# A change to a kernel

A Trainium2 kernel in raw Bass. Each change is traced through the code before it is run; then its result is given, and at the end why.

## The inputs

From the reference program:

~~~python
kernel_name = 'mk_lm_tower_d4_tok_ids512_r4_7ccc0a'
~~~

The reference program's inputs, by name, type and shape:

~~~text
x: int32 [8, 512]
L0_tok_conv_w: float32 [128, 8000, 3]
L0_attn_W_q: float32 [128, 128]
L0_attn_W_k: float32 [128, 128]
L0_attn_W_v: float32 [512, 128]
L0_attn_W_out: float32 [128, 512]
L0_ffn_gfc1_w: float32 [128, 128]
L0_ffn_gfc1_b: float32 [128]
L0_ffn_gfc2_w: float32 [8, 128]
L0_ffn_gfc2_b: float32 [8]
L0_ffn_W1: float32 [512, 128]
L0_ffn_b1: float32 [512]
L0_ffn_W2: float32 [128, 512]
L0_ffn_b2: float32 [128]
L0_ffn_ln_g: float32 [128]
L0_ffn_ln_b: float32 [128]
L0_ffn_tv_W1: float32 [8, 512, 128]
L0_ffn_tv_b1: float32 [8, 512]
L0_ffn_tv_W2: float32 [8, 128, 512]
L0_ffn_tv_b2: float32 [8, 128]
L0_ffn_tv_ln_g: float32 [8, 128]
L0_ffn_tv_ln_b: float32 [8, 128]
L1_attn_W_Q: float32 [128, 128]
L1_attn_W_K: float32 [128, 128]
L1_attn_W_V: float32 [128, 128]
L1_attn_W_G: float32 [128, 128]
L1_attn_W_O: float32 [128, 128]
L1_attn_gn_weight: float32 [128]
L1_attn_gn_bias: float32 [128]
L1_ffn_gate_weight: float32 [1, 128, 8]
L1_ffn_experts: float32 [8, 128, 128]
L2_attn_Wx: float32 [128, 64]
L2_attn_Wt: float32 [128, 64]
L2_attn_bt: float32 [64]
L2_attn_Wa: float32 [64, 1]
L2_attn_ba: float32 [1]
L2_ffn_router_w: float32 [8, 128]
L2_ffn_w_gate: float32 [8, 128, 256]
L2_ffn_w_up: float32 [8, 128, 256]
L2_ffn_w_down: float32 [8, 256, 128]
L3_attn_W: float32 [384, 128]
L3_attn_b: float32 [384]
L3_ffn_gate_w: float32 [64, 128]
L3_ffn_w1: float32 [64, 128, 64]
L3_ffn_w3: float32 [64, 128, 64]
L3_ffn_w2: float32 [64, 64, 128]
L3_ffn_sw1: float32 [128, 128]
L3_ffn_sw3: float32 [128, 128]
L3_ffn_sw2: float32 [128, 128]
~~~

## The kernel

This version passes the check below. Parts that the changes do not touch are left out, as marked.

~~~python
import numpy as np
import concourse.bass as bass
from concourse import mybir
from contextlib import ExitStack
F32 = mybir.dt.float32
I32 = mybir.dt.int32
U32 = mybir.dt.uint32
ALU = mybir.AluOpType
ACT = mybir.ActivationFunctionType
AX = mybir.AxisListType
P = 128
B, T, D = 8, 512, 128
NC_ = T // P
NT = B * NC_
NH = 8
# ... lines 16 to 37 left out
        self.sem = ctx.semaphore(name)
        self.per = per
    def at(self, i, k):
        return i * self.per + k
def shape_constants():
# ... lines 43 to 48 left out
    out = {
        "ident": np.eye(P),
        "prev": shift, "prev_edge": edge,
        "next": shift.T, "next_edge": edge.T,
# ... lines 53 to 136 left out
def conv_attention_and_modulated_ffn(ctx, nc, m):
# ... lines 138 to 142 left out
    loads = [(n, *m.load(m.ctx, n)) for n in ("ident", "prev", "prev_edge", "next", "next_edge")]
# ... lines 144 to 210 left out
    with nc.Block() as block:
# ... lines 212 to 257 left out
        def _(dve):
# ... lines 259 to 395 left out
            def scaled(i):
# ... lines 397 to 461 left out
            scaled(0)
# ... lines 463 to 467 left out
            scaled(1)
            output(2)
            inputs(3)
            scaled(2)
            output(3)
            scaled(3)
# ... lines 474 to 559 left out
        def _(pe):
            def conv(b):
# ... lines 562 to 569 left out
                nc.tensor.matmul(out[:, :, :], w["next"][:, :], g[:, :, 2 * D:3 * D], start=False, stop=True).then_inc(summed.sem, 1)
# ... lines 571 to 799 left out
            merge(1, 0)
            merge(1, 1)
            turn_g(PAIRS - 1)
            down(0)
            gate_g(PAIRS - 1)
            hidden(1)
            gates(1)
            biases(1)
            merge(2, 0)
            merge(2, 1)
            down(1)
            hidden(2)
            merge(3, 0)
            merge(3, 1)
            down(2)
            hidden(3)
            down(3)
            pe.wait_ge(f_sb.sem, f_sb.at(PAIRS - 1, 8))
            for s in S:
                pe.wait_ge(norm_r.ready.sem, s + 1)
                for c in range(NC_):
                    last = nc.tensor.transpose(m.bank[s][:, c * P:(c + 1) * P], XN[s][:, c, :], w["ident"][:, :])
                last.then_inc(rt_ps.sem, 1)
            for n in ("r_wq", "r_wk", "r_wg"):
                pe.wait_ge(m.loaded[n], 16)
            for s in S:
                pe.wait_ge(rt_sb.sem, s + 1)
                nc.tensor.matmul(m.bank[s][:, :], w["r_wq"][:, :], XT[s][:, :], start=True, stop=True)
            for s in S:
                nc.tensor.matmul(m.bank[2 + s][:, :], w["r_wk"][:, :], XT[s][:, :], start=True, stop=True)
            for s in S:
                pe.wait_ge(r_sb.sem, r_sb.at(PAIRS - 1, s + 1))
                nc.tensor.matmul(m.bank[6 + s][:, :], w["r_wg"][:, :], XT[s][:, :], start=True, stop=True)
def retention_and_balanced_experts(ctx, nc, m):
    S = range(2)
    sig = lambda name, per: Signal(ctx, nc, "re_" + name, per)
    w = m.w
    ahead = [(n, *m.load(m.ctx, n)) for n in ("a_wx", "a_wt", "a_bt", "a_wa", "a_ba")]
    late = [(n, *m.load(ctx, n)) for n in ("r_wo",
                                           "gate_w", "experts", "later_expert")]
    XN, XT, KT, KTOK = m.XN, m.XT, m.t512b, m.KTOK
    G, TH = [m.t512c[s][:, 0, :] for s in S], [m.t512c[s][:, 1, :] for s in S]
    A = [m.big[:, s * 8 * T:(s + 1) * 8 * T].rearrange("p (u c a t) -> p u c a t", u=8, c=2, a=2) for s in S]
    VP = [[m.big[:, (16 + 2 * s + par) * T:(17 + 2 * s + par) * T].rearrange("p (c n) -> p c n", c=NC_) for par in range(2)] for s in S]
    V = [m.big[:, (20 + s) * T:(21 + s) * T].rearrange("p (c n) -> p c n", c=NC_) for s in S]
    Y, SQ = [m.big[:, (22 + s) * T:(23 + s) * T] for s in S], [m.ST[s][:, 1, :] for s in S]
    ST = [m.ST[s][:, 0, :] for s in S]
    QPS = [[m.KM[s][:, 2 - 2 * k:4 - 2 * k, :].rearrange("p b t -> p (b t)") for s in S] for k in range(2)]
    QP = lambda i, s: QPS[i % 2][s]
    by_par = lambda v: v.rearrange("p (c a t) -> p c a t", c=NC_, a=2)
    by_c = lambda v: v.rearrange("p (c t) -> p c t", c=NC_)
    wv = ctx.sb("re_wv", [P, P])
    gvar = ctx.sb("re_gvar", [P, 2 * NC_ * NH])
    ready_for = ctx.sb("re_ready", [P, 2])
    norm = Norm(ctx, nc, m, "re")
    wv_ps, wv_sb, zeroed = sig("wv_ps", 0), sig("wv_sb", 0), sig("zeroed", 0)
    xt_ps, xt_sb, q_ps, q_sb, k_ps, k_sb = sig("xt_ps", 2), sig("xt_sb", 2), sig("q_ps", 2), sig("q_sb", 2), sig("k_ps", 2), sig("k_sb", 2)
    g_ps, g_sb, v_ps, v_sb, kt_ps, kt_sb = sig("g_ps", 2), sig("g_sb", 2), sig("v_ps", 2), sig("v_sb", 2), sig("kt_ps", 2), sig("kt_sb", 2)
    st_ps, st_sb, sc_ps, a_sb, av_ps = sig("st_ps", 6), sig("st_sb", 6), sig("sc_ps", 8), sig("a_sb", 16), sig("av_ps", 2)
    sq_sb, y_sb, var_ps, var_sb, root, rstd, wide_ps = (sig("sq_sb", 2), sig("y_sb", 2), sig("var_ps", 2), sig("var_sb", 2), sig("root", 1),
                                                        sig("rstd", 1), sig("wide_ps", 2))
    spread = sig("spread", 2)
    gn_sb, sum_sb, th_sb, z_sb, y_ps, h_sb = sig("gn_sb", 2), sig("sum_sb", 2), sig("th_sb", 2), sig("z_sb", 2), sig("y_ps", 2), sig("h_sb", 2)
    NS = NC_ - 1
    QB, KB, TB, OB = m.bank[0:2], m.bank[2:4], m.bank[6:8], m.bank[4:6]
    UNITS = [(s, half, pair) for s in S for half in range(2) for pair in range(2)]
    score_bank = lambda u, x: m.bank[2 * (u % 2) + x]
    N8 = NC_ * NH
# ... lines 868 to 874 stand in the diff
    WT = [ctx.sb(f"be_weights{h}", [P, NC_ * HE]) for h in range(HALVES)]
    colsum, rowsum = ctx.sb("be_colsum", [P, HE]), ctx.sb("be_rowsum", [P, NC_ * HB])
    m8 = ctx.sb("be_m8", [HE, 8, 8])
    few = ctx.sb("be_few", [HE, 2])
    GT, WK0, WK1, SEL, EQ, PRE = (m.KM[0][:, 2 + n, :] for n in range(6))
    WK = (WK0, WK1)
    YW = [m.KM[1][:, 2 + n, :].rearrange("p (e d) -> p e d", d=D) for n in range(4)]
    norm_b = Norm(ctx, nc, m, "be", slots=(2, 3))
    sig = lambda name, per=0: Signal(ctx, nc, "be_" + name, per)
    xb_ps, xb_sb, lg_ps, lg_sb = sig("xb_ps", 2), sig("xb_sb", 2), sig("lg_ps", 2), sig("lg_sb", 2)
    col_ps, sink_sb, one_sb, rest_zero = sig("col_ps", 1), sig("sink_sb", 6), sig("one_sb"), sig("rest_zero")
    gt_ps, pick, sel_sb, later_ps, w_in, w_ps, w_sb = (sig(n, 1) for n in ("gt_ps", "pick", "sel_sb", "later_ps", "w_in", "w_ps", "w_sb"))
# ... lines 887 to 893 stand in the diff
    axt_ps, axt_sb, kq_ps, kq_sb = sig("xt_ps"), sig("xt_sb"), sig("kq_ps"), sig("kq_sb")
    AB = m.bank[2:4]
    o = NT * (D + 1)
    KU0, QU0 = m.big[:, o:o + T], m.big[:, o + PAIRS * T:o + PAIRS * T + T]
    weight = lambda n, e: WT[n // TILES][:, n % NC_ * HE + n // NC_ % HB * E + e:n % NC_ * HE + n // NC_ % HB * E + e + 1]
    by_cb = lambda h: G8[h][:, :].rearrange("p (c b e) -> p c b e", c=NC_, b=HB)
    with nc.Block() as block:
        @block.sync
        def _(sp):
            for _, t, sem, src in late + ahead:
                sp.dma_start(t[:, :], src).then_inc(sem, 16)
        @block.gpsimd
        def _(pool):
            for s in S:
                for par in range(2):
                    nc.gpsimd.memset(VP[s][par][:, :, :], 0.0).then_inc(zeroed.sem, 1)
            pool.wait_ge(zeroed.sem, 4)
            nc.gpsimd.memset(SEL, 0.0).then_inc(rest_zero.sem, 1)
            norm.gpsimd(pool, 0)
            norm.gpsimd(pool, 1)
            norm_b.gpsimd(pool, 0)
            norm.gpsimd(pool, 2)
            norm_b.gpsimd(pool, 1)
# ... lines 917 to 923 stand in the diff
                pool.wait_ge(scaled.sem, scaled.at(n, 1))
                nc.gpsimd.tensor_tensor(y[:, 0:2, :], y[:, 0:2, :], y[:, 2:4, :], ALU.add).then_inc(four_sb.sem, 1)
                pool.wait_ge(four_sb.sem, four_sb.at(n, 1))
                nc.gpsimd.tensor_tensor(y[:, 0, :], y[:, 0, :], y[:, 1, :], ALU.add).then_inc(two_sb.sem, 1)
                pool.wait_ge(two_sb.sem, two_sb.at(n, 1))
                pool.wait_ge(acc[n % 2].sem, acc[n % 2].at(n // 2, 4))
                nc.gpsimd.tensor_tensor(h, h, y[:, 0, :], ALU.add).then_inc(out_sb.sem, 1)
            pool.wait_ge(out_sb.sem, out_sb.at(HALVES * TILES - 1, 1))
        @block.vector
        def _(dve):
            def front(i):
                for s in S:
                    if i:
                        dve.wait_ge(q_ps.sem, q_ps.at(i - 1, s + 1))
                    for par in range(2):
                        last = nc.vector.tensor_tensor(by_par(QP(i, s))[:, :, par, :], by_c(QB[s][:, :]), by_c(w[f"decay_q{par}"][:, :]), ALU.mult)
                    last.then_inc(q_sb.sem, 1)
                for s in S:
                    if i:
                        dve.wait_ge(k_ps.sem, k_ps.at(i - 1, s + 1))
                    nc.vector.tensor_tensor(KT[s][:, :], KB[s][:, :], w["decay_k"][:, :], ALU.mult).then_inc(k_sb.sem, 1)
            def states(i, c):
                for s in S:
                    dve.wait_ge(st_ps.sem, st_ps.at(i, 2 * c + s + 1))
                    nc.vector.tensor_tensor(ST[s][:, c * P:(c + 1) * P], TB[s][:, 0:P], w["same_head"][:, :], ALU.mult).then_inc(st_sb.sem, 1)
            def front_norm(i):
                norm.vector_stats(dve, i - 1, norm.pair(i))
                norm.vector_aggr(dve, i - 1)
            def normed(i, s):
                dve.wait_ge(wide_ps.sem, wide_ps.at(i, s + 1))
                nc.vector.tensor_tensor(Y[s], Y[s], OB[s][:, :], ALU.mult).then_inc(gn_sb.sem, 1)
            def gated(i):
                for s in S:
                    dve.wait_ge(gn_sb.sem, gn_sb.at(i, s + 1))
                    dve.wait_ge(g_sb.sem, g_sb.at(i, s + 1))
                    nc.vector.tensor_tensor(Y[s], Y[s], G[s], ALU.add).then_inc(sum_sb.sem, 1)
            def activated(i):
                for s in S:
                    dve.wait_ge(th_sb.sem, th_sb.at(i, s + 1))
                    nc.vector.scalar_tensor_tensor(TH[s], TH[s], 1.0, Y[s], ALU.add, ALU.mult).then_inc(z_sb.sem, 1)
            def residual(i):
                hs = norm.pair(i)
                for s in S:
                    dve.wait_ge(y_ps.sem, y_ps.at(i, s + 1))
                    nc.vector.scalar_tensor_tensor(hs[s], OB[s][:, :].rearrange("p (c d) -> p c d", c=NC_), 0.5, hs[s],
                                                   ALU.mult, ALU.add).then_inc(h_sb.sem, 1)
            def masks(i, us):
                for u in us:
                    s, half, pair = UNITS[u]
                    dve.wait_ge(sc_ps.sem, sc_ps.at(i, u + 1))
                    for x in range(2):
                        nc.vector.tensor_tensor(A[s][:, 2 * (2 * pair + x) + half, :, :, :].rearrange("p c a t -> p (c a) t"),
                                                score_bank(u, x)[:, :].rearrange("p (n t) -> p n t", n=4),
                                                w["causal"][:, :].rearrange("p (o t) -> p o t", o=1).broadcast_to([P, 4, P]),
                                                ALU.mult).then_inc(a_sb.sem, 1)
            def gate_stats(i):
                dve.wait_ge(h_sb.sem, h_sb.at(i, 2))
                norm_b.vector_stats(dve, i, norm.pair(i))
                norm_b.vector_aggr(dve, i)
            def gate_scale(i):
                if i:
                    dve.wait_ge(xb_ps.sem, xb_ps.at(i - 1, 2))
                norm_b.vector_scale(dve, i, norm.pair(i), XB)
            def gate_norm(i):
                gate_stats(i)
                gate_scale(i)
            def gate_logits(i):
                for s in S:
# ... lines 992 to 1049 left out
            def summed(n, e):
# ... lines 1051 to 1054 left out
                else:
                    dve.wait_ge(acc[n % 2].sem, acc[n % 2].at(n // 2, e))
                nc.vector.scalar_tensor_tensor(h, m.bank[E_B(n)[0]][:, e * D:(e + 1) * D], weight(n, e), h, ALU.mult, ALU.add).then_inc(acc[n % 2].sem, 1)
# ... lines 1058 to 1060 left out
            front_norm(1)
            for c in range(NS):
                states(0, c)
            for i in range(PAIRS):
                last = i + 1 == PAIRS
                masks(i, (0,))
                if i:
                    activated(i - 1)
                if last:
                    residual(i - 1)
                    for u in range(len(UNITS)):
                        if u:
                            masks(i, (u,))
                        for part in range(6):
                            balance(0, u, part)
                    ranked(0, 0)
                    ranked(0, 1)
                else:
                    masks(i, (1, 2))
                    if i:
                        residual(i - 1)
                    masks(i, (3,))
                    if i:
                        gate_stats(i - 1)
                    masks(i, (4,))
                    norm.vector_scale(dve, i, norm.pair(i + 1), XN)
                    masks(i, (5,))
                    if i:
                        gate_scale(i - 1)
                    masks(i, (6, 7))
                    front(i + 1)
                    if i + 2 < PAIRS:
                        front_norm(i + 2)
                for s in S:
                    dve.wait_ge(var_ps.sem, var_ps.at(i, s + 1))
                    nc.vector.tensor_scalar(gvar[:, s * N8:(s + 1) * N8], OB[s][:, 0:N8], 1.0 / DH, LN_EPS, ALU.mult, ALU.add).then_inc(var_sb.sem, 1)
                if last:
                    ranked(0, 2)
                elif i:
                    gate_logits(i - 1)
                dve.wait_ge(root.sem, root.at(i, 1))
                nc.vector.reciprocal(gvar[:, :], gvar[:, :]).then_inc(rstd.sem, 1)
                dve.wait_ge(rstd.sem, rstd.at(i, 1))
                for s in S:
                    nc.vector.tensor_copy(SQ[s].rearrange("p (n o) -> p n o", o=DH),
                                          gvar[:, s * N8:(s + 1) * N8].rearrange("p (n o) -> p n o", o=1).broadcast_to([P, N8, DH])).then_inc(spread.sem, 1)
                if last:
                    ranked(0, 3)
                    ranked(0, 4)
                    for s in S:
                        normed(i, s)
                    gated(i)
                    ranked(0, 5)
                    activated(i)
                    ranked(0, 6)
                    ranked(0, 7)
                    residual(i)
                else:
                    states(i + 1, 0)
                    normed(i, 0)
                    states(i + 1, 1)
                    normed(i, 1)
                    states(i + 1, 2)
                    gated(i)
            gate_norm(PAIRS - 2)
            selected(0)
            gate_norm(PAIRS - 1)
            gate_logits(PAIRS - 2)
# ... lines 1129 to 1135 stand in the diff
            for k in range(ITERS):
                for part in range(6):
                    balance(1, k, part)
                    if k + 1 < ITERS:
                        some(SUMS_AT_PART[part])
                    elif part == 1:
                        dve.wait_ge(out_sb.sem, out_sb.at(2 * NC_ - 1, 1))
                        norm_a.vector_stats(dve, 0, norm.pair(0))
                    elif part == 4:
# ... lines 1145 to 1157 stand in the diff
                    summed(n + 1, e)
            for k in range(2):
                dve.wait_ge(acc[k].sem, acc[k].at(TILES - 1, 4))
        @block.scalar
        def _(act):
            half_of = lambda v, par: v.rearrange("p c (g a k) -> p (c g) a k", a=2, k=DH)[:, :, par, :]
            def turned(i):
                for s in S:
                    act.wait_ge(xt_ps.sem, xt_ps.at(i - 1, s + 1))
                    nc.scalar.copy(XT[s][:, :], TB[s][:, :]).then_inc(xt_sb.sem, 1)
            def gates(i):
                for s in S:
                    if i:
                        act.wait_ge(g_ps.sem, g_ps.at(i - 1, s + 1))
                        act.wait_ge(sum_sb.sem, sum_sb.at(i - 1, s + 1))
                    nc.scalar.activation(G[s], TB[s][:, :], ACT.Identity, bias=w["gn"][:, 1:2]).then_inc(g_sb.sem, 1)
            def squares(i, s):
                act.wait_ge(av_ps.sem, av_ps.at(i, s + 1))
                nc.scalar.activation(SQ[s], OB[s][:, :], ACT.Square).then_inc(sq_sb.sem, 1)
                nc.scalar.activation(Y[s], OB[s][:, :], ACT.Copy, scale=w["gn"][:, 0:1]).then_inc(y_sb.sem, 1)
            def values(i):
                for s in S:
                    act.wait_ge(kt_ps.sem, kt_ps.at(i, s + 1))
                    nc.scalar.copy(KTOK[s][:, :, :], KB[s][:, 0:NS * P].rearrange("p (c k) -> p c k", c=NS)).then_inc(kt_sb.sem, 1)
                for s in S:
                    act.wait_ge(v_ps.sem, v_ps.at(i, s + 1))
                    v = by_c(QB[s][:, :])
                    for par in range(2):
                        nc.scalar.copy(half_of(VP[s][par][:, :, :], par), half_of(v, par))
                    nc.scalar.copy(V[s][:, :, :], v).then_inc(v_sb.sem, 1)
            def turned_b(i):
                for s in S:
                    act.wait_ge(xb_ps.sem, xb_ps.at(i, s + 1))
                    nc.scalar.copy(xta[:, (2 * i + s) * T:(2 * i + s + 1) * T], TB[s][:, :]).then_inc(xb_sb.sem, 1)
            def scale(n):
                act.wait_ge(e_ps.sem, e_ps.at(n, 1))
                if n >= 4:
                    act.wait_ge(out_sb.sem, out_sb.at(n - 4, 1))
                for e in range(4):
                    last = nc.scalar.activation(YW[n % 4][:, e, :], m.bank[E_B(n)[1]][:, e * D:(e + 1) * D], ACT.Copy, scale=weight(n, 4 + e))
                last.then_inc(scaled.sem, 1)
            act.wait_ge(wv_ps.sem, 1)
            nc.scalar.copy(wv[:, :], m.bank[5][:, 0:P]).then_inc(wv_sb.sem, 1)
            act.wait_ge(m.loaded["gn"], 16)
            act.wait_ge(zeroed.sem, 4)
            gates(0)
            values(0)
            for i in range(PAIRS):
                if i:
                    gates(i)
                squares(i, 0)
                if i + 1 < PAIRS:
                    turned(i + 1)
                    if i:
                        turned_b(i - 1)
                squares(i, 1)
                nc.scalar.activation(ready_for[:, 0:1], m.zeros[:, 0:1], ACT.Sqrt)
                act.wait_ge(var_sb.sem, var_sb.at(i, 2))
                nc.scalar.activation(gvar[:, :], gvar[:, :], ACT.Sqrt).then_inc(root.sem, 1)
                if i + 1 < PAIRS:
                    values(i + 1)
                nc.scalar.activation(ready_for[:, 1:2], m.zeros[:, 0:1], ACT.Tanh)
                for s in S:
                    act.wait_ge(sum_sb.sem, sum_sb.at(i, s + 1))
                    nc.scalar.activation(TH[s], Y[s], ACT.Tanh, scale=0.5).then_inc(th_sb.sem, 1)
            turned_b(PAIRS - 2)
# ... lines 1224 to 1230 stand in the diff
                        act.wait_ge(axt_ps.sem, s + 1)
                        nc.scalar.copy(XT[s][:, :], AB[s][:, :]).then_inc(axt_sb.sem, 1)
                    act.wait_ge(m.loaded["a_bt"], 16)
                    act.wait_ge(kq_ps.sem, 1)
# ... lines 1235 to 1240 stand in the diff
                for s in S:
                    pe.wait_ge(norm.ready.sem, norm.ready.at(i - 1, s + 1))
                    pe.wait_ge(st_sb.sem, st_sb.at(i - 1, 4 + s + 1))
                    pe.wait_ge(g_sb.sem, g_sb.at(i - 1, s + 1))
                    for c in range(NC_):
                        last = nc.tensor.transpose(TB[s][:, c * P:(c + 1) * P], XN[s][:, c, :], w["ident"][:, :])
                    last.then_inc(xt_ps.sem, 1)
            def keys(i):
                for s in S:
                    pe.wait_ge(xt_sb.sem, xt_sb.at(i - 1, s + 1))
                    if s == 0:
                        pe.wait_ge(a_sb.sem, a_sb.at(i - 1, 14))
                    nc.tensor.matmul(QB[s][:, :], w["r_wq"][:, :], XT[s][:, :], start=True, stop=True).then_inc(q_ps.sem, 1)
                pe.wait_ge(a_sb.sem, a_sb.at(i - 1, 16))
                for s in S:
                    nc.tensor.matmul(KB[s][:, :], w["r_wk"][:, :], XT[s][:, :], start=True, stop=True).then_inc(k_ps.sem, 1)
            def gate_inputs(i):
                for s in S:
                    pe.wait_ge(st_sb.sem, st_sb.at(i, 4 + s + 1))
                    nc.tensor.matmul(TB[s][:, :], w["r_wg"][:, :], XT[s][:, :], start=True, stop=True).then_inc(g_ps.sem, 1)
            def values(i):
                for s in S:
                    pe.wait_ge(k_sb.sem, k_sb.at(i, s + 1))
                    for c in range(NS):
                        last = nc.tensor.transpose(KB[s][:, c * P:(c + 1) * P], KT[s][:, c * P:(c + 1) * P], w["ident"][:, :])
                    last.then_inc(kt_ps.sem, 1)
                for s in S:
                    pe.wait_ge(q_sb.sem, q_sb.at(i, s + 1))
                    for c in range(NC_):
                        last = nc.tensor.matmul(QB[s][:, c * P:(c + 1) * P], XT[s][:, c * P:(c + 1) * P], wv[:, :], start=True, stop=True)
                    last.then_inc(v_ps.sem, 1)
            def states(i, c):
                for s in S:
                    if c == 0:
                        pe.wait_ge(kt_sb.sem, kt_sb.at(i, s + 1))
                        pe.wait_ge(v_sb.sem, v_sb.at(i, s + 1))
                        if i == 0:
                            pe.wait_ge(g_sb.sem, g_sb.at(i, s + 1))
                        elif i == 1:
                            pe.wait_ge(xt_sb.sem, xt_sb.at(i - 1, s + 1))
                        else:
                            pe.wait_ge(lg_sb.sem, lg_sb.at(i - 2, s + 1))
                    else:
                        pe.wait_ge(st_sb.sem, st_sb.at(i, 2 * (c - 1) + s + 1))
                    nc.tensor.matmul(TB[s][:, 0:P], KTOK[s][:, c, :], V[s][:, c, :],
                                     start=c == 0, stop=c == NS - 1, skip_group_check=True).then_inc(st_ps.sem, 1)
            def scores(i, us):
                for u in us:
                    s, half, pair = UNITS[u]
                    if u == 0:
                        pe.wait_ge(kt_sb.sem, kt_sb.at(i, 2))
                        pe.wait_ge(v_sb.sem, v_sb.at(i, 2))
                    if u >= 2:
                        pe.wait_ge(a_sb.sem, a_sb.at(i, 2 * (u - 1)))
                    for c in range(2):
                        for x in range(2):
                            r = 32 * (2 * pair + x)
                            t = (2 * half + c) * P
                            last = nc.tensor.matmul(score_bank(u, x)[:, c * 2 * P:(c + 1) * 2 * P], KT[s][r:r + 32, t:t + P],
                                                    QP(i, s)[r:r + 32, 2 * t:2 * t + 2 * P], start=True, stop=True)
                    last.then_inc(sc_ps.sem, 1)
            def attend(i, ss=S):
                for s in ss:
                    if i == PAIRS - 1:
                        pe.wait_ge(sink_sb.sem, sink_sb.at(ITERS - 1, 1))
                    pe.wait_ge(a_sb.sem, a_sb.at(i, 8 * s + 8))
                    pe.wait_ge(st_sb.sem, st_sb.at(i, 2 * (NS - 1) + s + 1))
# ... lines 1308 to 1317 left out
                            last = nc.tensor.matmul(OB[s][:, c * P:(c + 1) * P], ST[s][:, (c - 1) * P:c * P],
                                                    by_par(QP(i, s))[:, c, par, :], start=False, stop=par == 1, skip_group_check=True)
                    last.then_inc(av_ps.sem, 1)
            def variances(i, ss=S):
                for s in ss:
                    pe.wait_ge(sq_sb.sem, sq_sb.at(i, s + 1))
                    pe.wait_ge(y_sb.sem, y_sb.at(i, s + 1))
                    for c in range(NC_):
                        last = nc.tensor.matmul(OB[s][:, c * NH:(c + 1) * NH], SQ[s][:, c * P:(c + 1) * P], w["head_col"][:, :], start=True, stop=True)
                    last.then_inc(var_ps.sem, 1)
            def widen(i, ss=S):
                for s in ss:
                    pe.wait_ge(spread.sem, spread.at(i, s + 1))
                    for c in range(NC_):
                        last = nc.tensor.matmul(OB[s][:, c * P:(c + 1) * P], SQ[s][:, c * P:(c + 1) * P], w["ident"][:, :], start=True, stop=True)
                    last.then_inc(wide_ps.sem, 1)
            def project(i):
                for s in S:
                    pe.wait_ge(z_sb.sem, z_sb.at(i, s + 1))
                    for c in range(NC_):
                        last = nc.tensor.matmul(OB[s][:, c * P:(c + 1) * P], TH[s][:, c * P:(c + 1) * P], w["r_wo"][:, :], start=True, stop=True)
                    last.then_inc(y_ps.sem, 1)
            def turn_b(i):
                for s in S:
                    pe.wait_ge(norm_b.ready.sem, norm_b.ready.at(i, s + 1))
                    if i + 2 < PAIRS:
                        pe.wait_ge(xt_sb.sem, xt_sb.at(i + 1, s + 1))
                    elif i + 2 == PAIRS:
                        pe.wait_ge(g_sb.sem, g_sb.at(PAIRS - 1, s + 1))
                    else:
                        pe.wait_ge(lg_sb.sem, lg_sb.at(i - 1, s + 1))
                    for c in range(NC_):
                        last = nc.tensor.transpose(TB[s][:, c * P:(c + 1) * P], XB[s][:, c, :], w["ident"][:, :])
                    last.then_inc(xb_ps.sem, 1)
            def logits(i):
                if i == 0:
                    pe.wait_ge(m.loaded["gate_w"], 16)
                for s in S:
                    pe.wait_ge(xb_sb.sem, xb_sb.at(i, s + 1))
                    for c in range(NC_):
                        t = (2 * i + s) * T + c * P
                        last = nc.tensor.matmul(TB[s][:, c * E:(c + 1) * E], xta[:, t:t + P], w["gate_w"][:, :], start=True, stop=True)
                    last.then_inc(lg_ps.sem, 1)
            def columns(h, k):
                if k == 0:
                    pe.wait_ge(lg_sb.sem, lg_sb.at(2 * h + 1, 2))
                    pe.wait_ge(h_sb.sem, h_sb.at(2 + h, 2))
                else:
                    pe.wait_ge(sink_sb.sem, sink_sb.at(h * ITERS + k - 1, 6))
                nc.tensor.matmul(OB[0][:, 0:NC_ * HE], w["ones"][:, 0:P], G8[h][:, :], start=True, stop=True).then_inc(col_ps.sem, 1)
            def turn_gates(h):
                pe.wait_ge(sink_sb.sem, sink_sb.at(h * ITERS + ITERS - 1, 6))
                for c in range(NC_):
                    last = nc.tensor.transpose(GT_B(h)[0:HE, c * P:(c + 1) * P], G8[h][:, c * HE:(c + 1) * HE], w["ident"][:, :])
                last.then_inc(gt_ps.sem, 1)
            def later(h):
                if h == 0:
                    pe.wait_ge(m.loaded["later_expert"], 16)
                    pe.wait_ge(rest_zero.sem, 1)
                pe.wait_ge(sel_sb.sem, sel_sb.at(h, 1))
                nc.tensor.matmul(LATER_B(h)[0:HE, :], w["later_expert"][:, 0:HE], SEL, start=True, stop=True).then_inc(later_ps.sem, 1)
            def turn_weights(h):
                pe.wait_ge(w_in.sem, w_in.at(h, 1))
                for c in range(NC_):
                    last = nc.tensor.transpose(W_B(h)[:, c * P:(c + 1) * P], SEL[:, c * P:(c + 1) * P], w["ident"][:, :])
                last.then_inc(w_ps.sem, 1)
            def expert(n):
                b, c = at_tile(n)
# ... lines 1386 to 1394 stand in the diff
                    pe.wait_ge(scaled.sem, scaled.at(n - 3, 1))
                for q in range(2):
                    last = nc.tensor.matmul(m.bank[E_B(n)[q]][:, :], xta[:, b * T + c * P:b * T + (c + 1) * P], w["experts"][:, 512 * q:512 * q + 512],
                                            start=True, stop=True)
                last.then_inc(e_ps.sem, 1)
            for n in ("r_wvt", "center"):
                pe.wait_ge(m.loaded[n], 16)
            nc.tensor.matmul(m.bank[5][:, 0:P], w["r_wvt"][:, :], w["center"][:, :], start=True, stop=True).then_inc(wv_ps.sem, 1)
            pe.wait_ge(m.loaded["r_wo"], 16)
            pe.wait_ge(wv_sb.sem, 1)
            values(0)
            for c in range(NS):
                states(0, c)
            for i in range(PAIRS):
                scores(i, (0,))
                if i:
                    gate_inputs(i)
                if i + 1 == PAIRS:
                    project(i - 1)
                    columns(0, 0)
                    for u in range(1, len(UNITS)):
                        scores(i, (u,))
                        columns(0, u)
                    attend(i, (0,))
                    turn_gates(0)
                    attend(i, (1,))
                    variances(i)
                    widen(i)
                    project(i)
                else:
                    scores(i, (1, 2))
                    if i:
                        project(i - 1)
                    scores(i, (3, 4))
                    attend(i, (0,))
                    scores(i, (5, 6))
                    turn(i + 1)
                    scores(i, (7,))
                    if i:
                        turn_b(i - 1)
                    variances(i, (0,))
                    keys(i + 1)
                    attend(i, (1,))
                    if i:
                        logits(i - 1)
                    variances(i, (1,))
                    values(i + 1)
                    widen(i, (0,))
                    states(i + 1, 0)
                    widen(i, (1,))
                    states(i + 1, 1)
                    states(i + 1, 2)
            turn_b(PAIRS - 2)
            logits(PAIRS - 2)
            later(0)
            turn_b(PAIRS - 1)
            turn_weights(0)
            logits(PAIRS - 1)
# ... lines 1453 to 1464 stand in the diff
                    last = nc.tensor.transpose(AB[s][:, c * P:(c + 1) * P], XN[s][:, c, :], w["ident"][:, :])
                last.then_inc(axt_ps.sem, 1)
            pe.wait_ge(axt_sb.sem, 2)
            for k, name in enumerate(("a_wx", "a_wt")):
                pe.wait_ge(m.loaded[name], 16)
# ... lines 1470 to 1475 stand in the diff
            for n in range(TILES, 2 * TILES):
                expert(n)
class Top2:
    STEPS = 4
    def __init__(self, ctx, nc, m, tag, rows, E):
        self.nc, self.rows, self.E = nc, rows, E
        self.v8 = ctx.sb(tag + "_t2_v", [P, rows, 8])
        self.i8 = ctx.sb(tag + "_t2_i", [P, rows, 8], U32)
        self.place = ctx.sb(tag + "_t2_place", [P, 2 * rows])
        self.oh = ctx.sb(tag + "_t2_oh", [P, 2 * rows, E])
        self.step = Signal(ctx, nc, tag + "_t2_step", self.STEPS)
        self.ramp = m.w["ramp"][:, 64 - E:64].rearrange("p (o e) -> p o e", o=1).broadcast_to([P, 2 * rows, E])
    def over(self, v):
        return v.rearrange("p (n o) -> p n o", o=1).broadcast_to([P, 2 * self.rows, self.E])
    def values(self, dve, i, logits):
        nc = self.nc
        for t in range(self.rows):
            last = nc.vector.max(self.v8[:, t, :], logits[:, t, :])
        last.then_inc(self.step.sem, 1)
        dve.wait_ge(self.step.sem, self.step.at(i, 1))
    def places(self, dve, i, logits):
        nc = self.nc
        for t in range(self.rows):
            last = nc.vector.max_index(self.i8[:, t, :], self.v8[:, t, :], logits[:, t, :])
        last.then_inc(self.step.sem, 1)
        dve.wait_ge(self.step.sem, self.step.at(i, 2))
        nc.vector.tensor_scalar(self.place[:, :].rearrange("p (k n) -> p n k", k=2), self.i8[:, :, 0:2],
                                -1.0, float(self.E), ALU.mult, ALU.add).then_inc(self.step.sem, 1)
        dve.wait_ge(self.step.sem, self.step.at(i, 3))
        nc.vector.tensor_tensor(self.oh[:, :, :], self.ramp, self.over(self.place[:, :]), ALU.is_equal).then_inc(self.step.sem, 1)
def batch_attention(ctx, nc, m, banks_summed, banks_gated, first_products):
    S = range(2)
    sig = lambda name, per: Signal(ctx, nc, "ba_" + name, per)
    w = m.w
    L = B
    H4 = m.h[:, :, :].rearrange("p (l c) d -> p l c d", l=L)
    PR = [m.big[:, l * L * D:(l + 1) * L * D] for l in range(L)]
    o = L * L * D
    V = [m.big[:, o + n * L * D:o + (n + 1) * L * D] for n in range(2)]
    QT, KT = m.big[:, o + 2 * L * D:o + 3 * L * D], m.big[:, o + 3 * L * D:o + 4 * L * D]
    QK = [m.KM[l // 4][:, 2 * (l % 4):2 * (l % 4) + 2, :].rearrange("p a t -> p (a t)") for l in range(L)]
    SC, MK, EX, SH = m.t512a[0][:, :], m.t512a[1][:, :], m.t512b[0][:, :], m.t512b[1][:, :]
    slot = lambda l: 2 * (l % 4) + l // 4
    mx = ctx.sb("ba_mx", [P, L * NH])
    some = ctx.sb("ba_some", [P, L * NH])
    XN, XT = m.XN, m.XT
    TURN = [m.bank[0], m.bank[1]]
    QP, KP, VP = [m.bank[2], m.bank[3]], [m.bank[0], m.bank[1]], [m.bank[2], m.bank[3]]
    SP, SPT, OUT = m.bank[4], m.bank[5], [m.bank[6], m.bank[7]]
    norm = Norm(ctx, nc, m, "ba")
    xt_ps, xt_sb, q_ps, q_sb, k_ps, k_sb, v_ps, v_sb = (sig(n, 2) for n in ("xt_ps", "xt_sb", "q_ps", "q_sb", "k_ps", "k_sb", "v_ps", "v_sb"))
    qk, sc_ps, sh_sb, sct_ps, st, ex_in, ex_sb = sig("qk", L), sig("sc_ps", 2), sig("sh_sb", 1), sig("sct_ps", 1), sig("st", 8), sig("ex_in", 1), sig("ex_sb", 1)
    pv, sum_ps, h_sb = sig("pv", L), sig("sum_ps", 2), sig("h_sb", 2)
    norm_m = Norm(ctx, nc, m, "cp")
    MX = [m.big[:, s * T:(s + 1) * T].rearrange("p (c d) -> p c d", c=NC_) for s in S]
    mt_ps = Signal(ctx, nc, "cp_xt_ps", 2)
    by_m = lambda v: v.rearrange("p (l m h) -> p l h m", l=L, m=L)
    by_lh = lambda v: v.rearrange("p (l h) -> p l h", l=L)
    wide_m = lambda v: v.rearrange("p (l o h) -> p l o h", l=L, o=1).broadcast_to([P, L, L, NH])
    lmh = lambda v: v.rearrange("p (l m h) -> p l m h", l=L, m=L)
    XC = [m.t512c[1][:, s, :] for s in S]
    made = lambda c, k: qk.at(c - 1, k)
    def chunk(c):
        more = m.h_more[:, :, :].rearrange("p (l c) d -> p l c d", c=NC_)
        return [more[:, 4 * s:4 * s + 4, c, :] for s in S]
    def on_gpsimd(pool):
        for c in range(1, NC_):
            norm.gpsimd(pool, c - 1)
        norm_m.gpsimd(pool, 0)
    def on_vector(dve):
# ... lines 1546 to 1553 left out
        for c in range(NC_):
# ... lines 1555 to 1580 left out
            link(nc.vector.tensor_scalar(some[:, :], mx[:, :], -1e38, None, ALU.is_gt))
# ... lines 1582 to 1585 left out
            link(nc.vector.tensor_tensor(mx[:, :], mx[:, :], some[:, :], ALU.mult))
# ... lines 1587 to 1596 left out
    def on_scalar(act):
# ... lines 1598 to 1614 left out
        for c in range(NC_):
# ... lines 1616 to 1622 left out
            nc.scalar.activation(EX, SC, ACT.Exp, scale=DH ** -0.5).then_inc(ex_sb.sem, 1)
# ... lines 1624 to 1699 left out
def attention_experts_and_batch_attention(ctx, nc, m):
# ... lines 1701 to 1733 left out
    LAST = COUNT - 1
# ... lines 1735 to 1765 left out
    assert begin(0, EP - 1) + SUM[1] < CS + 27 and begin(0, EP - 1) + LIFTED < CS + START + 1 and SUM[0] > DOWN[1] + 5
# ... lines 1767 to 1770 left out
    LAST_NORM, LAST_SCALE, LAST_TURN_X, LAST_COPY_X, LAST_ROUTE = 9, 11, 6, 7, 7
# ... lines 1772 to 1787 left out
    with nc.Block() as block:
# ... lines 1789 to 1811 left out
        def _(dve):
# ... lines 1813 to 1852 left out
            def route(j, tile, step):
                logits, e2_at, shares = (LAST_LOGITS, LAST_E2, LAST_SHARES) if j == COUNT - 1 else (LOGITS, E2, SHARES)
                stats, aggr, scale = (LAST_NORM, LAST_NORM, LAST_SCALE) if j == LAST else (NORM, NORM + 1, NORM + 3)
# ... lines 1856 to 1860 left out
                if step == scale:
# ... lines 1862 to 1912 left out
            def iteration(n, i, before, attention=True):
                for step in range(CS):
# ... lines 1915 to 1917 left out
                    if before is not None and step == (LATE_W if attention else LAST_W):
                        weights(n - 1, 1)
                    if before is not None and step == (ATTENDED if attention else LAST_ATTENDED):
# ... lines 1921 to 1929 left out
                    if before is not None:
# ... lines 1931 to 1951 left out
        def _(act):
# ... lines 1953 to 1974 left out
            def units(j, step):
                for v in begun(j, step, TANH):
# ... lines 1977 to 1979 left out
                    nc.scalar.activation(TH, GATE[:, :, :], ACT.Tanh, scale=0.5).then_inc(th_sb.sem, 1)
# ... lines 1981 to 2028 left out
        def _(pe):
            def turn_scores(n, g, free):
                pe.wait_ge(ex.sem, ex.at(n, g + 1))
                if free is not None:
# ... lines 2033 to 2157 left out
def capacity_mixture(ctx, nc, m):
# ... lines 2159 to 2220 left out
    with nc.Block() as block:
# ... lines 2222 to 2282 left out
        def _(dve):
# ... lines 2284 to 2286 left out
            def scale(i):
                norms[i % 2].vector_scale(dve, nth(i), norms[i % 2].pair(i), [tiles(i, s) for s in S])
            def choose(i):
# ... lines 2290 to 2316 left out
                assert n[0] == B_STEPS
            def place(i):
# ... lines 2319 to 2342 left out
                assert n[0] == C_STEPS
# ... lines 2344 to 2373 left out
            scale(1)
# ... lines 2375 to 2378 left out
            scale(2)
# ... lines 2380 to 2382 left out
            scale(3)
# ... lines 2384 to 2411 left out
        def _(act):
# ... lines 2413 to 2435 left out
            for u in range(UN + 1):
# ... lines 2437 to 2441 left out
                if u >= 1:
# ... lines 2443 to 2446 left out
                    nc.scalar.activation(TH(v), GU(v)[:, 0:CAP], ACT.Tanh, scale=0.5).then_inc(th_sb.sem, 1)
# ... lines 2448 to 2564 left out
def build(nc, dram, out, upto=None):
    whole = Layer(nc)
    with whole:
# ... lines 2568 to 2585 left out
        if upto is not None:
# ... lines 2587 to 2678 left out
~~~

## The check

Each version is built for the chip and then run in the instruction-level simulator with its race detector on. The run must end, and the outputs must be finite and agree with the reference within bounds. A version can fail by a data race, a semaphore race, a deadlock, NaN or inf, wrong values, a read of memory that it has not written, or a refusal by the build. The simulator fills memory that was never written with NaN and refuses most reads of bytes that still belong to an earlier tile.

## Change 1, to the kernel above

~~~diff
--- before.py
+++ after.py
@@ -868,7 +868,8 @@
     E, M, ITERS, HALVES = 8, T // 8, 8, 2
     HB, HE = B // HALVES, B // HALVES * E
     TILES = HB * NC_
-    SUMS_AT_PART, SUMS_AT_CHOICE = (0, 2, 0, 2, 1, 3), (4, 4)
+    SUMS_AT_PART, SUMS_AT_ROUND, SUMS_AT_CHOICE = (0, 1, 0, 2, 1, 2), (2, 2, 2, 2, 2, 2, 1, 0), (4, 5)
+    ISSUED, BEFORE_TURN, SCALE_ROUND = (2, 4, 5, 7, 8, 10, 11, 13), 14, 4
     xta = ctx.sb("be_xt", [P, B * T])
     XB = [ctx.sb(f"be_x{s}", [P, NC_, D]) for s in S]
     G8 = [ctx.sb(f"be_gates{h}", [P, NC_ * HE]) for h in range(HALVES)]
@@ -887,7 +888,7 @@
     e_ps, scaled, four_sb, two_sb, out_sb = (sig(n, 1) for n in ("e_ps", "scaled", "four_sb", "two_sb", "out_sb"))
     acc = [sig(f"acc{k}", 4) for k in range(2)]
     GT_B, LATER_B, W_B = (lambda h: m.bank[4 * h]), (lambda h: m.bank[1 + 4 * h]), (lambda h: m.bank[4 * h])
-    E_B = lambda n: ((0, 1), (2, 3), (6, 7))[n % 3]
+    E_B = lambda n: ((0, 1), (6, 7), (2, 3))[n % 3]
     at_tile = lambda n: (n // NC_, n % NC_)
     norm_a = Norm(ctx, nc, m, "ap")
     sig = lambda name, per=0: Signal(ctx, nc, "ap_" + name, per)
@@ -917,7 +918,7 @@
             norm_b.gpsimd(pool, 2)
             norm_b.gpsimd(pool, 3)
             for n in range(HALVES * TILES):
-                if n == TILES - 2:
+                if n == TILES - 6:
                     norm_a.gpsimd(pool, 0)
                 b, c = at_tile(n)
                 y, h = YW[n % 4], m.h[:, b * NC_ + c, :]
@@ -1129,7 +1130,7 @@
             weighted(0)
             kept(0)
             gate_logits(PAIRS - 1)
-            sums = iter([(n + d, e) for n in range(0, TILES, 2) for e in range(4) for d in range(2)])
+            sums = iter([(0, 0), (0, 1)] + [x for n in range(TILES) for x in ((n, 2), (n + 1, 0), (n, 3), (n + 1, 1)) if x[0] < TILES])
             def some(count):
                 for _ in range(count):
                     summed(*next(sums))
@@ -1145,13 +1146,15 @@
                         norm_a.vector_aggr(dve, 0)
             for r in range(M // 8):
                 ranked(1, r)
-                if r == 1:
+                some(SUMS_AT_ROUND[r])
+                if r == SCALE_ROUND:
                     norm_a.vector_scale(dve, 0, norm.pair(0), XN)
             selected(1)
             some(SUMS_AT_CHOICE[0])
             weighted(1)
             some(SUMS_AT_CHOICE[1])
             kept(1)
+            assert next(sums, None) is None
             for n in range(TILES, 2 * TILES, 2):
                 for e in range(4):
                     summed(n, e)
@@ -1224,7 +1227,7 @@
             turned_b(PAIRS - 1)
             for h in range(HALVES):
                 act.wait_ge(w_sb.sem, w_sb.at(h, 1))
-                for n in range(h * TILES, (h + 1) * TILES):
+                for n in range(h * TILES, BEFORE_TURN) if h == 0 else range(TILES, 2 * TILES):
                     scale(n)
                 if h == 0:
                     for s in S:
@@ -1235,6 +1238,8 @@
                     nc.scalar.copy(KU0, AB[0][:, :]).then_inc(kq_sb.sem, 1)
                     act.wait_ge(kq_ps.sem, 2)
                     nc.scalar.activation(QU0, AB[1][:, :], ACT.Identity, bias=w["a_bt"][:, 0:1]).then_inc(kq_sb.sem, 1)
+                    for n in range(BEFORE_TURN, TILES):
+                        scale(n)
         @block.tensor
         def _(pe):
             def turn(i):
@@ -1386,9 +1391,9 @@
                 if n == 0:
                     pe.wait_ge(m.loaded["experts"], 16)
                     pe.wait_ge(w_sb.sem, 1)
-                if n == 2:
+                if n == 1:
                     pe.wait_ge(lg_sb.sem, lg_sb.at(PAIRS - 1, 2))
-                if n == TILES:
+                if n == BEFORE_TURN:
                     pe.wait_ge(kq_sb.sem, 2)
                 if n >= 3:
                     pe.wait_ge(acc[(n - 3) % 2].sem, acc[(n - 3) % 2].at((n - 3) // 2, 4))
@@ -1453,12 +1458,13 @@
             expert(0)
             for k in range(ITERS):
                 columns(1, k)
-                for n in (2 * k + 1, 2 * k + 2):
-                    if n < TILES:
-                        expert(n)
+                for n in range(ISSUED[k - 1] if k else 1, ISSUED[k]):
+                    expert(n)
             turn_gates(1)
-            pe.wait_ge(acc[(TILES - 3) % 2].sem, acc[(TILES - 3) % 2].at((TILES - 3) // 2, 4))
-            pe.wait_ge(scaled.sem, scaled.at(TILES - 3, 1))
+            for n in range(ISSUED[-1], BEFORE_TURN):
+                expert(n)
+            pe.wait_ge(acc[(BEFORE_TURN - 3) % 2].sem, acc[(BEFORE_TURN - 3) % 2].at((BEFORE_TURN - 3) // 2, 4))
+            pe.wait_ge(scaled.sem, scaled.at(BEFORE_TURN - 3, 1))
             for s in S:
                 pe.wait_ge(norm_a.ready.sem, s + 1)
                 for c in range(NC_):
@@ -1470,6 +1476,8 @@
                 for s in S:
                     last = nc.tensor.matmul(AB[k][T // 8 * s:T // 8 * (s + 1), :], w[name][:, :], XT[s][:, :], start=True, stop=True)
                 last.then_inc(kq_ps.sem, 1)
+            for n in range(BEFORE_TURN, TILES):
+                expert(n)
             later(1)
             turn_weights(1)
             pe.wait_ge(w_sb.sem, 2)
~~~

### Trace

1. The hunks in order.
 - Constants: `SUMS_AT_PART` becomes (0,1,0,2,1,2), a new `SUMS_AT_ROUND` (2,2,2,2,2,2,1,0), `SUMS_AT_CHOICE` (4,5), `ISSUED`, `BEFORE_TURN` 14, `SCALE_ROUND` 4.
 - `E_B`: the bank pairs (2,3) and (6,7) swap places in the cycle of three.
 - Pool: `norm_a.gpsimd` moves from before tile 14 to before tile 10.
 - Vector: a new order in `sums`; sums go into the `ranked` rounds; `norm_a.vector_scale` moves from r=1 to r=4; an assert is added.
 - Scalar: `scale` 0..13 come before the turn, 14 and 15 after it.
 - Tensor: the waits inside `expert` move to n=1 and n=14, experts are issued by `ISSUED`, the turn waits on tile 11, and experts 14, 15 follow the kq matmuls.

2. Count of `sums`. TILES = 4*4 = 16 and T//8 = 64, so there are 8 rounds. The list holds 2 + 15*4 + 2 = 64 entries (n=15 drops its two n+1 entries). Consumption: 6 per iteration for k=0..6 is 42; rounds give 13, making 55; choices give 9, making 64. `assert next(sums, None) is None` holds and no `next` runs short.

3. Does the new order break `acc`? Positions: (n,0) is 4n-1 for n>=1, (n,1) is 4n+1, (n,2) is 4n+2, and (n,3) is 4n+4 for n<15. Within a tile e rises 0,1,2,3. On one parity, (n+2,0) stands at 4n+7, after (n,3) at 4n+4. So `acc[n % 2].at(n // 2, e)` counts exactly the earlier e of that tile plus all four of each earlier same-parity tile. (0,0),(0,1) are adjacent, and (0,1) waits for `acc[0]` >= 1, so the accumulation into `h` is held by a semaphore. At the end (15,3) is entry 63, ahead of (16,0) and (17,0). All increments come from the Vector queue, which the Trainium skill describes as strict FIFO.

4. Are experts issued before the Vector engine needs them? During iteration k the entries 6k..6k+5 run, so the highest tile begun is floor((6k+6)/4): 1,3,4,6,7,9,10 for k=0..6. The Tensor queue has issued up to `ISSUED[k]-1` after `columns(1,k)`: 1,3,4,6,7,9,10. These match exactly. k=7 has no sums and issues 11 and 12; 13 follows `turn_gates(1)`. Rounds: (11,0) is entry 43 in r=0, (12,0) is 47 in r=2, (13,0) is 51 in r=4; all are issued by then. The body of `summed` for e=0 is left out.

5. Can an expert's wait hold back the next `columns`, which the next `balance` needs? Expert n waits on `acc` of n-3, whose last entry is 4(n-3)+4.
 - k=1: expert 3 needs entry 4, done in k=0.
 - k=3: expert 6 needs entry 16, done in k=2.
 - k=6: expert 10 needs entry 32, done in k=5.
 - k=7: experts 11 and 12 need 36 and 40; entry 41 is the last of k=6.
 - Expert 13 needs 44, the first of r=1; `turn_gates(1)`, which feeds the ranking, is already ahead of it.
 None waits on a sum that lies behind the columns it blocks.

6. The turn. The Tensor engine waits for acc of tile 11 (entry 48, r=3), `scaled` of 11, then `norm_a.ready`. `vector_scale` is at r=4, after entry 49..51's round position is reached; it needs nothing of experts 14 or 15. Then the scalar copies use `axt_ps` and `kq_ps`, and `kq_sb` reaches 2. Expert 14 waits for that and for acc 11. Its first sum (14,0) is entry 55, the first of `some(4)` after `selected(1)`. Entries 55..58 are (14,0),(13,3),(14,1),(14,2). Expert 15 needs acc 12, entry 52 in r=5. `later(1)` follows expert 15, so `weighted(1)` can be served without entries 59..63. Those are (15,0),(14,3),(15,1),(15,2),(15,3), with expert 15 already issued.

7. Pool. `norm_a.gpsimd` after tile 9 stalls the queue until the aggregate at k=7 part 4. Does anything before that need Pool tile 10? The Vector engine waits at part 1 for `out_sb.at(7, 1)`, that is tiles 0..7. acc 7 is entry 32 and `scale(7)` needs only `out_sb` of 3. `scale(13)` needs `out_sb` of 9, still ahead of the moved call. `scaled` of 11 needs `out_sb` of 7. No cycle closes. Pair 0 is batches 0 and 1, tiles 0..7, so later tiles do not touch the rows that norm_a reads.

8. Scalar order. `scale(0..13)` needs `e_ps` of at most 13, all issued before the turn's waits. After the second `kq_sb` increment come `scale(14)` and `scale(15)`, waiting on `e_ps` 14, 15 and `out_sb` 10, 11. Pool tiles 10 and 11 need scaled and acc of 10 and 11, all earlier. Then h=1 waits `w_sb` 2, and `TILES..31` follow in order, so `scaled` keeps one increment per tile in sequence. `YW[n % 4]` is still protected by `out_sb.at(n - 4, 1)`.

9. Banks. Tile n now uses (0,1),(6,7),(2,3) for n%3 = 0,1,2.
 - Expert 1 takes 6,7, which are `TB` and held the last logits; `lg_sb.at(PAIRS - 1, 2)` has moved to n=1 and closes it. `gate_logits(PAIRS - 1)` precedes every sum on the Vector engine, so the wait is met.
 - Expert 2 takes 2,3 with no wait of its own. Their last users were scores of the last pair, read by `masks`; `attend` waits `a_sb.at(i, 8 * s + 8)` for both s earlier on the same Tensor queue.
 - Expert 0 on 0,1 keeps its wait on `w_sb`.
 - Transposes into `AB` (2,3): the last expert there is 11, and exactly acc 11 and scaled 11 are awaited. Expert 12 is on 0,1 and 13 on 6,7, so neither is touched.
 - Expert 14 overwrites 2,3 after `kq_sb` 2, which covers both scalar reads. Expert 15 is on 0,1, 16 on 6,7 behind acc 13, 17 on 2,3 behind acc 14.
 - `columns` and the h=1 gates and weights stay on 4 and 5, outside the cycle.

10. Data read by moved work. `XN` was last read by the turn of the last pair long before r=4. `KU0` and `QU0` in `m.big` lie where A was, and attend has ended before columns(1,0) passes its `h_sb` wait. Tiles 14 and 15 read `WT[0]` and batch 3 of `xta`, written once. No new operand kind or memory is introduced, and no tile grows.

11. Weighing. The issue counts, sum positions and bank waits agree at every trip traced; no fault was found. The riskiest new access is expert 14 on banks 2,3 right after the turn, closed by `if n == BEFORE_TURN: pe.wait_ge(kq_sb.sem, 2)`, with the turn itself closed by the acc and scaled waits on tile 11. Left-out helper bodies carry the remaining risk. The forecast is that the version passes.

Verdict before the run: it passes the check (chance of passing: 90 in 100).

### Result

The version passed the check. It also gave the right result on a Trainium2 chip.

## Why change 1 passed

A near version deadlocked:

~~~text
DeadlockException: Deadlock detected!
simulate(): machine quiescent with 36 timeline(s) still parked — deadlock:
  core 0 I-3412: parked on SemWait { wait: SyncWait { sync_type: semaphore, id: 194, ant_name: Some("be_acc0"), wait_mode: sem_ge_imm, wait_value: Some(28), wait_reg: None }, receive_overhead_ns: 35 }
  core 0 I-4506: parked on SemWait { wait: SyncWait { sync_type: semaphore, id: 198, ant_name: Some("ap_norm_root"), wait_mode: sem_ge_imm, wait_value: Some(1), wait_reg: None }, receive_overhead_ns: 7 }
[cut]
~~~

From that version to this one:

~~~diff
--- before.py
+++ after.py
@@ -919,5 +919,5 @@
             norm_b.gpsimd(pool, 3)
             for n in range(HALVES * TILES):
-                if n == TILES - 2:
+                if n == TILES - 6:
                     norm_a.gpsimd(pool, 0)
                 b, c = at_tile(n)
~~~

The riskiest point is the order between the Pool norm and the sums that now run among the `ranked` rounds. `norm_a.vector_scale` comes in round 4, after `some(SUMS_AT_ROUND[r])` has spent entries 50 and 51. Pool must therefore reach `norm_a.gpsimd(pool, 0)` without any sum past entry 51.

`if n == TILES - 6:` puts that call after tile 9. Pool's wait for tile 9 is met by (9,3), entry 40, which runs in iteration 6.

The near version has `TILES - 2`, so Pool must first finish tiles 0 to 13. Tile 12 waits for `acc[0].at(6, 4)`, which is 28. The increment belongs to (12,3), entry 52, in round 5. Vector is held in round 4 by the norm, which Pool has not yet issued. The message shows `be_acc0` at 28 and `ap_norm_root` at 1. The first is Pool's wait: the only other printed wait for 28, at expert 15, lies behind the turn, which itself waits for the norm, and any wait at (14,0), whose branch of `summed` is left out, lies behind round 4. The second is likely Vector's in `vector_scale`; the body of `Norm` is not printed.

The rule comes from the code: both queues run in order, and each waited for what the other had queued later.

The trace in hindsight. The forecast was right. Steps 2 to 6 settle the counts, and step 7 comes nearest the deciding place. Step 7 asks only what the moved call holds up behind it. That Pool reaches the call before round 4, by tile 9's wait on entry 40, is not stated, though steps 3 and 6 give the positions needed; step 11 names a PSUM bank access as the riskiest instead. Steps 4, 7 and 10 rest in part on left-out bodies (`summed`, `Norm`, the end of `balance`), and the pass settles those doubts for this order.

To carry over. When sums are moved between a norm's statistics and its scale, check in both directions: what the Pool norm call delays, and whether every Pool tile ahead of it needs only sums that Vector issues before the scale.
